# A change to a kernel

A Trainium2 kernel in Tile for eight cores. Each change is traced through the code before it is run; then its result is given, and at the end why.

## The inputs

From the reference program:

~~~python
kernel_name = 'mk_perceiver_d1_seqx_r4_216559'
~~~

The reference program's inputs, by name, type and shape, before any split over the cores:

~~~text
x: bfloat16 [1, 256, 512]
ctx_512: bfloat16 [1, 4096, 128]
L0_xattn_Wq: bfloat16 [2048, 512]
L0_xattn_w_kc_q: bfloat16 [16, 128, 384]
L0_xattn_w_kc_kv: bfloat16 [16, 128, 128]
L0_xattn_W_qr: bfloat16 [16, 384, 64]
L0_xattn_W_kr: bfloat16 [16, 128, 64]
L0_xattn_Wo: bfloat16 [512, 2048]
L0_attn_ln_w: bfloat16 [512]
L0_attn_ln_b: bfloat16 [512]
L0_attn_W_in: bfloat16 [512, 1536]
L0_attn_W_out: bfloat16 [512, 512]
L0_ffn_w1: bfloat16 [1408, 512]
L0_ffn_w2: bfloat16 [512, 1408]
L0_ffn_w3: bfloat16 [1408, 512]
~~~

## The kernel

This version passes the check below. Parts that the changes do not touch are left out, as marked.

~~~python
from contextlib import ExitStack
import numpy as np
import ml_dtypes
from concourse import mybir
import concourse.bass as bass
from concourse.mybir import AluOpType as A, ActivationFunctionType as AF, AxisListType as AX, EngineType as ET
BF = mybir.dt.bfloat16
F32 = mybir.dt.float32
G8 = [list(range(8))]
ALLAX = ("core_a", "core_b", "hbm")
MAGIC = 12582912.0
EPS = 1e-5
# ... lines 13 to 26 left out
def _tables():
# ... lines 28 to 30 left out
    inv = np.repeat(inv, 2)
# ... lines 32 to 39 left out
    inv = np.repeat(inv, 2)
# ... lines 41 to 48 left out
    ang = np.repeat(pos[:, None] * inv[None, :], 2, axis=1)
    C = np.ones((256, 2, 4, 32))
    C[..., :16] = np.cos(ang)[:, None, None, :]
    S = np.zeros((256, 2, 4, 16))
# ... lines 53 to 63 left out
def _consts():
    bf = ml_dtypes.bfloat16
    ident = np.eye(128, dtype=np.float32)
# ... lines 67 to 73 left out
    return np.concatenate([ident, sel.reshape(128, 256), i32, bones], axis=1).astype(bf)
def kernel(tc, ins, outs):
    nc = tc.nc
    V, S, P, T = nc.vector, nc.scalar, nc.gpsimd, nc.tensor
# ... lines 78 to 91 left out
    Win = ins["L0_attn_W_in"]
    Wout = ins["L0_attn_W_out"]
    lnw = ins["L0_attn_ln_w"]
    lnb = ins["L0_attn_ln_b"]
    w1, w2, w3 = ins["L0_ffn_w1"], ins["L0_ffn_w2"], ins["L0_ffn_w3"]
    out = outs[0]
    def mm(o, l, r, start=True, stop=True):
        return T.matmul(o, lhsT=l, rhs=r, start=start, stop=stop)
    with ExitStack() as stack, tc.sbuf_pool(name="sb", bufs=1) as sb, tc.sbuf_pool(name="wk", bufs=1) as wk, tc.manual_schedule():
# ... lines 101 to 104 left out
        wqn = sb.tile([128, 2, 512], BF, name="wqn")
        wkr = sb.tile([128, 2, 64], BF, name="wkr")
        wkcq_t = sb.tile([128, 2, 384], BF, name="wkcq_t")
        qtab = sb.tile([128, 3, 2, 256], BF, name="qtab")
        wqr = sb.tile([128, 3, 2, 64], BF, name="wqr")
        wkv_t = sb.tile([128, 2, 128], BF, name="wkv_t")
        wo_t = sb.tile([128, 4, 256], BF, name="wo_t")
        xr4 = sb.tile([128, 512], BF, name="xr4")
# ... lines 113 to 121 stand in the diff
        pid = nc.sync.partition_id()
        S.dma_start(out=kv[:], in_=ctx[0].rearrange("(p j) d -> p j d", j=4))
        S.dma_start(out=cst[:, 0:128], in_=d_cst[:, 0:128])
        nc.sync.dma_start(out=kvt[:].rearrange("p s j d -> p s (j d)"), in_=d_kvtab[bass.ds(pid, 1), :, :].rearrange("o p (s f) -> p (o s) f", s=2))
        nc.sync.dma_start(out=wqn[:], in_=Wq.rearrange("(h k) d -> k h d", h=2))
        nc.sync.dma_start(out=wkr[:], in_=Wkr.rearrange("h d r -> d h r"))
        for h in range(2):
# ... lines 129 to 134 stand in the diff
        bones = cst[:, 512:640]
        c512 = sb.tile([128, 1], BF, name="c512")
        V.memset(c512[:], 1.0 / 512.0)
        wmf = sb.tile([128, 2], F32, name="wmf")
        wmb = sb.tile([128, 2], BF, name="wmb")
        warm = sb.tile([128, 512], BF, name="warm")
        V.memset(warm[:], 0.0)
        onef = sb.tile([128, 128], F32, name="onef")
        V.memset(onef[:], 1.0)
        mhalf = sb.tile([128, 2], F32, name="mhalf")
        V.memset(mhalf[:], -0.5)
        magc = sb.tile([128, 1], F32, name="magc")
        V.memset(magc[:], MAGIC)
        wst = sb.tile([128, 4], F32, name="wst")
        V.memset(wst[:], 0.0)
        kvr = sb.tile([128, 4, 130], BF, name="kvr")
# ... lines 151 to 158 stand in the diff
        KV = [sb.tile([128, 8, 260], BF, name=f"KV{i}") for i in range(2)]
        KT = [sb.tile([128, 8, 256], BF, name=f"KT{i}") for i in range(2)]
        xc = sb.tile([128, 2, 512], BF, name="xc")
        hT = sb.tile([128, 4, 2, 128], BF, name="hT")
        wqT = sb.tile([128, 4, 2, 128], BF, name="wqT")
        qkT = sb.tile([128, 2, 256], BF, name="qkT")
        wqrT = sb.tile([128, 576], BF, name="wqrT")
        wkrT = sb.tile([128, 128], BF, name="wkrT")
        Wt = sb.tile([128, 2, 2, 3, 128], BF, name="Wt")
        RS = sb.tile([128, 256], F32, name="RS")
        D2 = sb.tile([128, 2, 128], F32, name="D2")
# ... lines 170 to 180 stand in the diff
        wp = sb.tile([128, 4, 1536], BF, name="wp")
        wop = sb.tile([128, 4, 512], BF, name="wop")
        wom = sb.tile([128, 4], BF, name="wom")
        bwr = sb.tile([128, 384], F32, name="bwr")
        lwT = sb.tile([128, 8], F32, name="lwT")
        brep = sb.tile([128, 4, 32], BF, name="brep")
        xcL = sb.tile([128, 128], F32, name="xcL")
# ... lines 188 to 194 left out
        KTR = sb.tile([128, 8, 128], BF, name="KTR")
        VR = sb.tile([128, 8, 128], BF, name="VR")
        fr = sb.tile([32, 8, 512], BF, name="fr")
        cc = stack.enter_context(tc.collective(
            replica_groups=G8, sems=13,
            shared_outs=[KT[0][:], KT[1][:], KV[0][:], KV[1][:], wsr[:], Q1[:], Q3[:], recv[:], KTR[:], VR[:], Q2[:], fr[:]]))
        incs = {}
        def send(k, dst, src, **kw):
            incs[k] = cc.remote_dma_broadcast_einops(dst, src, remote_sem=cc.sems[k], **kw)
        def wait(k, t):
            cc.wait_inc(cc.sems[k], incs[k], acquire=[t])
        px_ = stack.enter_context(tc.psum_pool(name="px", bufs=1))
        def X(shape, dt, nm):
            return px_.tile(shape, dt, name=nm, tag="X", bufs=2)
        def OA(shape, dt, nm):
            return px_.tile(shape, dt, name=nm, tag="OA", bufs=1)
        def OB(shape, dt, nm):
            return px_.tile(shape, dt, name=nm, tag="OB", bufs=1)
        def dummy(scr, n, cols=256):
            for _ in range(n):
                mm(scr[:, 0:cols], warm[:, 0:128], warm[:, 0:cols])
        with tc.psum_pool(name="ps", bufs=1) as ps:
            def SS(nm):
                return ps.tile([128, 2, 512], F32, name=nm, tag="S", bufs=2)
            def SB(nm):
                return ps.tile([128, 2, 1024], BF, name=nm, tag="S", bufs=2)
            scr = OA([128, 512], F32, "scr")
            dummy(scr, 8, 512)
# ... lines 223 to 229 left out
            S.copy(jx[:, 0:2], warm[:, 0:2])
            S.activation(jx[:], xt[:, 1, :], AF.Copy, accum_out=sx[:, 0:1])
            V.bn_stats(st[:], xt[:, 0, :])
            V.bn_aggr(mv[:], st[:])
            V.tensor_scalar(mu_1[:], sx[:, 0:1], 1.0 / 512.0, None, A.mult)
            V.tensor_scalar(xc[:, 0, :], xt[:, 0, :], mv[:, 0:1], None, A.subtract)
            V.tensor_scalar(xc[:, 1, :], xt[:, 1, :], mu_1[:], None, A.subtract)
            S.activation(jx[:], xc[:, 1, :], AF.Square, accum_out=sx[:, 1:2])
# ... lines 238 to 240 left out
            V.tensor_tensor(t1[:], kv[:], kvt[:, 0], A.mult)
            V.tensor_tensor(t2[:, :, 0:64], kv[:, :, 64:128], kvt[:, 1, :, 0:64], A.mult)
            V.tensor_tensor(t2[:, :, 64:128], kv[:, :, 0:64], kvt[:, 1, :, 64:128], A.mult)
            ph = [SB("ph"), SB("ph")]
            for i in range(2):
                for c in range(4):
                    T.transpose(ph[i][:, 0, c * 128:(c + 1) * 128], xc[:, i, c * 128:(c + 1) * 128], ident)
            S.copy(hT[:, :, 0, :], ph[0][:, 0, 0:512].rearrange("p (c k) -> p c k", c=4))
            V.tensor_copy(hT[:, :, 1, :], ph[1][:, 0, 0:512].rearrange("p (c k) -> p c k", c=4))
            V.tensor_tensor(kf, t1[:], t2[:], A.add)
            V.tensor_scalar(vv[:, 0:1], mv[:, 1:2], EPS, None, A.add)
            V.tensor_scalar(vv[:, 1:2], sx[:, 1:2], 1.0 / 512.0, EPS, A.mult, A.add)
            P.tensor_tensor(rs[:], vv[:], mhalf[:], A.pow)
            for i in range(2):
                P.tensor_scalar(D2[:, i, :], ident, rs[:, i:i + 1], None, A.mult)
            pw = [OB([128, 512], BF, "pw0"), X([128, 512], BF, "pw1")]
            for h in range(2):
                for c in range(4):
                    T.transpose(pw[h][:, c * 128:(c + 1) * 128], wqn[:, h, c * 128:(c + 1) * 128], ident)
            S.copy(wqT[:, :, 0, :], pw[0][:].rearrange("p (c k) -> p c k", c=4))
            V.tensor_copy(wqT[:, :, 1, :], pw[1][:].rearrange("p (c k) -> p c k", c=4))
            ptr = X([128, 512], BF, "ptr")
# ... lines 263 to 269 stand in the diff
            send(3, KV[1][:], kvr[:, 2:4, :].rearrange("p j d -> p (j d)"), repeat="R p f -> S p R f")
            wait(0, KT[0][:])
            wait(1, KV[0][:])
            wait(2, KT[1][:])
            wait(3, KV[1][:])
            pr = X([128, 512], BF, "pr")
            for c in range(3):
                T.transpose(pr[:, c * 128:(c + 1) * 128], wqr[:, c].rearrange("p h r -> p (h r)"), ident)
            T.transpose(pr[:, 384:512], wkr[:].rearrange("p h r -> p (h r)"), ident)
            V.tensor_copy(wqrT[:, 0:384], pr[:, 0:384])
            V.tensor_copy(wqrT[:, 384:576], pr[:, 0:192])
            V.tensor_copy(wkrT[:], pr[:, 384:512])
            pq = [SS("pq0"), SS("pq1")]
            for h in range(2):
# ... lines 284 to 290 stand in the diff
                        mm(tiles[h][:, c * 128:(c + 1) * 128], wqrT[64 * h:64 * h + 64, 192 * v + 128 * c:192 * v + 128 * c + 128], wkrT[64 * h:64 * h + 64, :])
            qcs = []
            def qbig(c):
                pb = SS("pb")
                for h in range(2):
                    mm(pb[:, 0, h * 256:(h + 1) * 256], wkcq_t[:, h, c * 128:(c + 1) * 128], qkT[:, h, :])
                qb = wk.tile([128, 2, 256], BF, name="qb", bufs=3)
                S.copy(qb[:].rearrange("p h q -> p (h q)"), pb[:, 0, :])
                qc = wk.tile([128, 2, 2, 256], BF, name="qc", bufs=3)
                for v in range(2):
                    eng = P if (c, v) == (0, 1) else V
                    eng.tensor_tensor(qc[:, v], qb[:], qtab[:, c, v:v + 1, :].broadcast_to([128, 2, 256]), A.mult)
                qcs.append(qc)
            pwt = [OB([128, 384], F32, "pwt0"), X([128, 384], F32, "pwt1")]
# ... lines 305 to 307 left out
            dummy(scr, 1)
            qbig(0)
            prs = X([128, 256], F32, "prs")
            mm(prs[:], onef[:], D2[:].rearrange("p i f -> p (i f)"))
            qbig(1)
            S.copy(RS[:], prs[:])
            pwt = [OB([128, 384], F32, "pwt2"), X([128, 384], F32, "pwt3")]
            wtil(1, pwt)
            qbig(2)
            for h in range(2):
                S.copy(Wt[:, h, 1].rearrange("p c d -> p (c d)"), pwt[h][:])
            dummy(scr, 5)
            pqt = [X([128, 256], F32, "pqt0"), OB([128, 256], F32, "pqt1")]
            order = [(0, 0), (1, 0), (1, 1), (2, 0), (2, 1), (0, 1)]
            for c, v in order:
                for h in range(2):
                    mm(pqt[h][:], Wt[:, h, v, c, :], qcs[c][:, v, h, :], start=(c == 0 and v == 0), stop=(c == 0 and v == 1))
            for h in range(2):
                V.tensor_tensor(qT[:, h, :], pqt[h][:], RS[:], A.mult)
            def later(out_, in_):
# ... lines 328 to 349 stand in the diff
                t, r = g // 8, g % 8
                s_ = SS("s_")
                for l in range(2):
                    mm(s_[:, l, :], KT[t][:, r, l * 128:(l + 1) * 128], qT[:].rearrange("p h q -> p (h q)"))
                pp = wk.tile([128, 2, 512], BF, name="pp", bufs=4)
                S.activation(pp[:], s_[:], AF.Exp)
                return pp
            def av(g, pp):
                t, r = g // 8, g % 8
                for l in range(2):
                    for k in range(4):
                        mm(po[k // 2][:, k % 2, 0:129], pp[:, l, k * 128:(k + 1) * 128],
                           KV[t][:, r, l * 130:l * 130 + 129], start=(g == 0 and l == 0 and k % 2 == 0), stop=(g == 15 and l == 1 and k % 2 == 1))
# ... lines 363 to 370 stand in the diff
            def wsum_b():
                wsum = late["ws"]
                pwx = X([128, 3], F32, "pwx")
                mm(pwx[:], onef[:], wsum[:])
                V.tensor_scalar(swb[:], pwx[:], 1.0 / (1408.0 * 512.0), EPS, A.mult, A.max)
                V.tensor_scalar(thp[:], swb[:], 0.5, None, A.mult)
                V.tensor_scalar(thn[:], swb[:], -0.5, None, A.mult)
            def M_m():
                pwm = X([128, 2], F32, "pwm")
                for h in range(2):
                    for j in range(4):
                        mm(pwm[:, h:h + 1], wo_t[:, j, h * 128:(h + 1) * 128], c512[:], start=(j == 0), stop=(j == 3))
                V.tensor_copy(wmf[:], pwm[:])
                V.tensor_copy(wmb[:], wmf[:])
            def M_a(h):
                pw_ = X([128, 512], BF, "pw_")
                for j in range(4):
                    T.transpose(pw_[:, j * 128:(j + 1) * 128], wo_t[:, j, h * 128:(h + 1) * 128], ident)
                woT = wk.tile([128, 512], BF, name="woT", bufs=2)
                V.tensor_scalar(woT[:], pw_[:], wmf[:, h:h + 1], None, A.subtract)
                late["woT", h] = woT
            def M_b(h):
                pm = X([128, 512], F32, "pm")
                mm(pm[:], wkv_t[:, h, :], late["woT", h][:])
                if h:
                    V.tensor_copy(M[:, h, :], pm[:])
                else:
                    S.copy(M[:, h, :], pm[:])
            def M_c():
                pmm = X([128, 2], F32, "pmm")
# ... lines 401 to 418 stand in the diff
                n = 128 * ns
                ka = wk.tile([128, 256], F32, name="ka", bufs=2)
                kb = wk.tile([128, 8, 8, 2], F32, name="kb", bufs=2)
                s0 = src[:, o:o + n]
                sv = s0.rearrange("p (s i w) -> p s i w", s=4 * ns, w=2)
                tv = rtab[:, 256 + c0 // 2:256 + c0 // 2 + n // 2].rearrange("p (s i w) -> p s i w", s=4 * ns, w=2)
                V.tensor_tensor(ka[:, 0:n], s0, rtab[:, c0:c0 + n], A.mult)
                V.tensor_tensor(kb[:, 0:4 * ns, :, 0], sv[:, :, 0:8, 1], tv[:, :, :, 0], A.mult)
                V.tensor_tensor(kb[:, 0:4 * ns, :, 1], sv[:, :, 0:8, 0], tv[:, :, :, 1], A.mult)
                kav = ka[:, 0:n].rearrange("p (s f) -> p s f", s=4 * ns)
                if rr is None:
                    dv = dst.rearrange("p (s f) -> p s f", s=4 * ns)
                    V.tensor_tensor(dv[:, :, 0:16], kav[:, :, 0:16], kb[:, 0:4 * ns].rearrange("p s i w -> p s (i w)"), A.add)
                    V.tensor_copy(dv[:, :, 16:32], kav[:, :, 16:32])
                else:
# ... lines 434 to 449 stand in the diff
                if b == 3:
                    S.activation(wp[:, b, :], win[:, b, :], AF.Copy, scale=lwT[:, b:b + 1])
                else:
                    V.tensor_scalar(wp[:, b, :], win[:, b, :], lwT[:, b:b + 1], None, A.mult)
            def side_x():
                st2 = wk.tile([128, 6], F32, name="st2")
                V.bn_stats(st2[:], xr4[:])
                V.bn_aggr(mux[:], st2[:])
                for c in range(4):
                    sl = slice(32 * c, 32 * c + 32)
                    V.tensor_scalar(xcL[sl, :], xr4[sl, c * 128:(c + 1) * 128], mux[sl, 0:1], None, A.subtract)
                V.tensor_scalar(xcN[:], xr4[0:32, :], mux[0:32, 0:1], None, A.subtract)
            def side_wout():
                sm = wk.tile([128, 4], F32, name="sm_")
                jk = jx
                for b in range(4):
                    V.tensor_scalar(jk[:], wout[:, b, :], 0.0, 0.0, A.add, A.add, accum_out=sm[:, b:b + 1])
                nmw = wk.tile([128, 4], F32, name="nmw")
                V.tensor_scalar(nmw[:], sm[:], 1.0 / 512.0, None, A.mult)
                V.tensor_copy(wom[:], nmw[:])
                for b in range(4):
                    V.tensor_scalar(wop[:, b, :], wout[:, b, :], nmw[:, b:b + 1], None, A.subtract)
            def wsum_r():
# ... lines 473 to 483 stand in the diff
                    pps.append(scores(g + 2))
                av(g, pps[g])
                for f in sides.get(g, []):
                    f()
            for h in range(2):
                V.reciprocal(rden[:, h, :], po[h][:, :, 128])
            for qt in range(2):
                S.activation(ctxN[:, 2 * qt, :], po[0][:, qt, 0:128], AF.Copy, scale=rden[:, 0, qt:qt + 1])
                V.tensor_scalar(ctxN[:, 2 * qt + 1, :], po[1][:, qt, 0:128], rden[:, 1, qt:qt + 1], None, A.mult)
            pct = [X([128, 256], BF, "pct0"), X([128, 256], BF, "pct1")]
            for qt in range(2):
                for h in range(2):
                    T.transpose(pct[qt][:, h * 128:(h + 1) * 128], ctxN[:, 2 * qt + h, :], ident)
            V.tensor_copy(ctxT[:, 0:2, :].rearrange("p k d -> p (k d)"), pct[0][:])
            S.copy(ctxT[:, 2:4, :].rearrange("p k d -> p (k d)"), pct[1][:])
            pM = [SS("pM0"), SS("pM1")]
            pmn = X([128, 2], F32, "pmn")
            for qt in range(2):
                for h in range(2):
                    mm(pM[qt][:, 0, :], ctxT[:, 2 * qt + h, :], M[:, h, :], start=(h == 0), stop=(h == 1))
                for h in range(2):
                    mm(pmn[:, qt:qt + 1], ctxT[:, 2 * qt + h, :], Mm[:, h:h + 1], start=(h == 0), stop=(h == 1))
            V.tensor_copy(par[:, 0, 0:512], pM[0][:, 0, :])
            S.copy(par[:, 1, 0:512], pM[1][:, 0, :])
            V.tensor_copy(par[:, :, 512], pmn[:])
# ... lines 509 to 517 stand in the diff
                T.transpose(px[:, j * 128:(j + 1) * 128], qo[:, j * 176:j * 176 + 128], ident)
            for j in range(4):
# ... lines 520 to 525 stand in the diff
            def LT(nm):
                return X([128, 130], F32, nm)
            scr = B("D", [128, 512], F32, "scr2")
            L1 = LT("L1")
            R1 = OA([128, 512], F32, "R1")
            for qt in range(2):
                mm(L1[:, 128:129], sel4[:, qt, :], recv[:, qt, 512:513], start=(qt == 0), stop=(qt == 1))
            for c in range(4):
                for qt in range(2):
                    mm(L1[32 * c:32 * c + 32, 0:128], sel4[:, qt, 0:32], recv[:, qt, c * 128:(c + 1) * 128], start=(qt == 0), stop=(qt == 1))
            for qt in range(2):
# ... lines 537 to 562 stand in the diff
            V.transpose(KTs[:], kf2[:])
# ... lines 564 to 571 stand in the diff
            qTs = wk.tile([128, 128], BF, name="qTs")
            V.transpose(qTs[:], qf[:])
            send(10, Q2[:, 0:8, :], sA[:], repeat="R (u a) f -> S (R a) u f", sizes={"a": 16})
            send(11, Q2[:, 8:11, :], sB[:], repeat="R (u a) f -> S (R a) u f", sizes={"a": 16})
            wait(8, KTR[:])
            wait(9, VR[:])
            wait(5, Q1[:])
            wait(6, Q3[:])
            wait(10, Q2[:, 0:8, :])
            wait(11, Q2[:, 8:11, :])
            xrc = sb.tile([128, 128], F32, name="xrc")
            xrh = sb.tile([128, 128], BF, name="xrh")
            xrl = sb.tile([128, 128], BF, name="xrl")
            rx1 = wk.tile([128, 1], F32, name="rx1")
            x1c = wk.tile([128, 128], F32, name="x1c")
# ... lines 587 to 603 stand in the diff
            pS = [B("B", [128, 256], F32, "pS0"), B("C", [128, 256], F32, "pS1"), OB([128, 256], F32, "pS2"), OA([128, 256], F32, "pS3")]
            for hh in range(4):
                for g in range(4):
                    sl = slice(32 * g, 32 * g + 32)
                    mm(pS[hh][sl, :].rearrange("p (r t) -> p r t", r=8), qTs[sl, 32 * hh:32 * hh + 32], KTR[sl, :, 32 * hh:32 * hh + 32])
# ... lines 609 to 623 stand in the diff
            V.tensor_tensor(Dq[:], i32x4[:, 0:32].unsqueeze(1).broadcast_to([128, 4, 32]), rd[:].unsqueeze(2).broadcast_to([128, 4, 32]), A.mult)
            pC = B("C", [128, 128], F32, "pC")
            pRD = LT("pRD")
            mm(pRD[:, 0:128], bones, Dq[:].rearrange("p h q -> p (h q)"))
            RDs = wk.tile([128, 128], F32, name="RDs")
            V.tensor_copy(RDs[:], pRD[:, 0:128])
            for hh in range(4):
                for i in range(2):
                    for g in range(4):
                        mm(pC[32 * g:32 * g + 32, 32 * hh:32 * hh + 32], VR[:, 2 * g + i, 32 * hh:32 * hh + 32], PTs[:, hh, i, 32 * g:32 * g + 32], start=(i == 0), stop=(i == 1))
            c2T = wk.tile([128, 4, 32], BF, name="c2T")
            V.tensor_tensor(c2T[:].rearrange("p h q -> p (h q)"), pC[:], RDs[:], A.mult)
            L2 = LT("L2")
            for hh in range(4):
                for c in range(4):
                    mm(L2[32 * c:32 * c + 32, 128:129], c2T[:, hh, :], wom[:, hh:hh + 1], start=(hh == 0), stop=(hh == 3))
            for hh in range(4):
                for c in range(4):
                    mm(L2[32 * c:32 * c + 32, 0:128], c2T[:, hh, :], wop[:, hh, c * 128:(c + 1) * 128], start=(hh == 0), stop=(hh == 3))
            for w in range(2):
                for hh in range(4):
                    for c in range(4):
                        mm(R2[w][32 * c:32 * c + 32, :], c2T[:, hh, :], wop[:, hh, w * 256:(w + 1) * 256], start=False, stop=(hh == 3))
            x2c = wk.tile([128, 128], F32, name="x2c")
            V.tensor_tensor(x2c[:], L2[:, 0:128], xrc[:], A.add)
# ... lines 649 to 674 stand in the diff
            pA = [OA([128, 192], F32, "pA0"), B("B", [128, 160], F32, "pA1")]
            UU = ((0, 6), (6, 11))
            for pz, Qz, u0, u1 in ((pB, Q3, 0, 11), (pA[0], Q1, 0, 6), (pA[1], Q1, 6, 11)):
                for b in range(4):
                    for g in range(4):
                        mm(pz[32 * g:32 * g + 32, :].rearrange("p (u s a) -> p u s a", u=u1 - u0, s=2), xqT[:, b, :],
# ... lines 681 to 694 stand in the diff
            S.copy(pBs[:], pB[:])
            th = wk.tile([128, 352], F32, name="th")
# ... lines 697 to 724 stand in the diff
            tq2 = th
            hq = wk.tile([128, 352], BF, name="hq")
            V.tensor_scalar(tq2[:, 0:192], ub[:, 0:192], s2[:], MAGIC, A.mult, A.add)
            S.activation(tq2[:, 192:352], ub[:, 192:352], AF.Identity, bias=magc[:], scale=s2[:])
            for u0, u1 in UU:
                sl = slice(32 * u0, 32 * u1)
                V.tensor_scalar(hq[:, sl], tq2[:, sl], MAGIC, None, A.subtract)
                V.transpose(hqT[:, u0:u1, :].rearrange("p u t -> p (u t)"), hq[:, sl])
                for u in range(u0, u1):
                    for c in range(4):
                        mm(pO[32 * c:32 * c + 32, 0:128], hqT[:, u, :], Q2[:, u, c * 128:(c + 1) * 128], start=(u == 0), stop=(u == 10))
            fo = sb.tile([128, 128], BF, name="fo")
            V.scalar_tensor_tensor(fo[:], pO[:, 0:128], sh[:], x2f[:], A.mult, A.add)
            send(12, fr[:].rearrange("t r (c f) -> t r c f", c=4), fo[:], repeat="R (c t) f -> S t R c f", sizes={"c": 4})
            wait(12, fr[:])
            nc.sync.dma_start(out=out[0].rearrange("(r t) f -> t r f", r=8), in_=fr[:])
~~~

## The check

Each version is built for the chip and then run in the instruction-level simulator with its race detector on. The run must end, and the outputs must be finite and agree with the reference within bounds. A version can fail by a data race, a semaphore race, a deadlock, NaN or inf, wrong values, a read of memory that it has not written, or a refusal by the build. The simulator fills memory that was never written with NaN and refuses most reads of bytes that still belong to an earlier tile. Tile gives a tile its slot at its first write; tiles of one tag take their slots in the order in which the code first writes them, while other ready work may be reordered; a deadlock over slots is found when the kernel is built.

## Change 1, to the kernel above

~~~diff
--- before.py
+++ after.py
@@ -113,9 +113,9 @@
         rtab = sb.tile([128, 384], F32, name="rtab")
         win = sb.tile([128, 4, 1536], BF, name="win")
         wout = sb.tile([128, 4, 512], BF, name="wout")
-        lr = sb.tile([8, 128], BF, name="lr")
-        w1n = sb.tile([128, 6, 128], BF, name="w1n")
-        w3n = sb.tile([128, 6, 128], BF, name="w3n")
+        lr = sb.tile([128, 2, 4], BF, name="lr")
+        w1n = sb.tile([88, 2, 512], BF, name="w1n")
+        w3n = sb.tile([88, 2, 512], BF, name="w3n")
         w2n = sb.tile([128, 4, 176], BF, name="w2n")
         late = {}
         nc.sync.dma_start(out=xt[:], in_=x[0].rearrange("(p i) d -> p i d", i=2))
@@ -129,6 +129,9 @@
             nc.sync.dma_start(out=wqr[:, :, h, :], in_=Wqr[h].rearrange("(c p) r -> p c r", p=128))
         nc.sync.dma_start(out=wkcq_t[:], in_=wkcq.rearrange("h k q -> k h q"))
         nc.sync.dma_start(out=qtab[:], in_=d_qtab[:, :].rearrange("p (c s f) -> p c s f", c=3, s=2))
+        nc.sync.dma_start(out=w1n[:], in_=w1.rearrange("(i p) d -> p i d", p=88))
+        nc.sync.dma_start(out=w3n[:], in_=w3.rearrange("(i p) d -> p i d", p=88))
+        nc.sync.dma_start(out=w2n[:], in_=w2.rearrange("(j p) c -> p j c", p=128))
         ident = cst[:, 0:128]
         sel4 = cst[:, 128:384].rearrange("p (q c t) -> p q (c t)", q=2, c=4)
         i32x4 = cst[:, 384:512]
@@ -151,8 +154,6 @@
         V.memset(kvr[:, :, 128:130], 1.0)
         par = sb.tile([128, 2, 514], BF, name="par")
         V.memset(par[:, :, 513:514], 0.0)
-        P.memset(w1n[:, 5, :], 0.0)
-        P.memset(w3n[:, 5, :], 0.0)
         P4 = sb.tile([128, 128], F32, name="P4")
         kvTa = sb.tile([128, 256], BF, name="kvTa")
         kvTb = sb.tile([128, 256], BF, name="kvTb")
@@ -170,11 +171,11 @@
         qT = sb.tile([128, 2, 256], BF, name="qT")
         M = sb.tile([128, 2, 512], BF, name="M")
         Mm = sb.tile([128, 2], BF, name="Mm")
-        Q1 = sb.tile([128, 8, 4, 192], BF, name="Q1")
-        Q3 = sb.tile([128, 8, 4, 192], BF, name="Q3")
+        Q1 = sb.tile([128, 8, 4, 176], BF, name="Q1")
+        Q3 = sb.tile([128, 8, 4, 176], BF, name="Q3")
         Q2 = sb.tile([128, 11, 512], BF, name="Q2")
-        sn1 = sb.tile([128, 768], BF, name="sn1")
-        sn3 = sb.tile([128, 768], BF, name="sn3")
+        sn1 = sb.tile([128, 704], BF, name="sn1")
+        sn3 = sb.tile([128, 704], BF, name="sn3")
         sA = sb.tile([128, 512], BF, name="sA")
         sB = sb.tile([48, 512], BF, name="sB")
         swb = sb.tile([128, 3], F32, name="swb")
@@ -263,7 +264,7 @@
             for j in range(4):
                 T.transpose(ptr[:, j * 128:(j + 1) * 128], kvr[:, j, 0:128], ident)
             S.copy(kvTa[:], ptr[:, 0:256])
-            anchor = S.copy(kvTb[:], ptr[:, 256:512])
+            S.copy(kvTb[:], ptr[:, 256:512])
             send(0, KT[0][:], kvTa[:], repeat="R p f -> S p R f")
             send(1, KV[0][:], kvr[:, 0:2, :].rearrange("p j d -> p (j d)"), repeat="R p f -> S p R f")
             send(2, KT[1][:], kvTb[:], repeat="R p f -> S p R f")
@@ -284,7 +285,7 @@
                 for c in range(4):
                     mm(pq[h][:, 0, 0:256], wqT[:, c, h, :], hT[:, c, :, :], start=(c == 0), stop=(c == 3))
             V.tensor_copy(qkT[:, 0, :], pq[0][:, 0, 0:256])
-            S.copy(qkT[:, 1, :], pq[1][:, 0, 0:256])
+            anchor = S.copy(qkT[:, 1, :], pq[1][:, 0, 0:256])
             def wtil(v, tiles):
                 for c in range(3):
                     for h in range(2):
@@ -328,22 +329,14 @@
                 i = nc.sync.dma_start(out=out_, in_=in_)
                 tc.add_manual_dep(i.ins, anchor.ins.name, SYNC, reason="after kv")
                 return i
-            for wn, w in ((w1n, w1), (w3n, w3)):
-                for c in range(4):
-                    later(wn[32 * c:32 * c + 32, 0:5, :], w[0:160, c * 128:(c + 1) * 128].rearrange("(k h) f -> h k f", h=32))
-                    later(wn[32 * c:32 * c + 16, 5, :], w[160:176, c * 128:(c + 1) * 128])
-            later(w2n[:], w2.rearrange("(j p) c -> p j c", p=128))
-            for c in range(4):
-                later(xr4[32 * c:32 * c + 32, :], x[0, bass.ds(pid * 32, 32), :])
+            later(xr4[:].rearrange("(c t) f -> c t f", c=4), x[0, bass.ds(pid * 32, 32), :].unsqueeze(0).broadcast_to([4, 32, 512]))
             later(wo_t[:], Wo.rearrange("(j p) c -> p j c", p=128))
             later(wkv_t[:], wkckv.rearrange("h k d -> k h d"))
-            later(lr[0:4, :].rearrange("q (c f) -> q c f", c=4), lnw.rearrange("(c q f) -> q c f", c=4, q=4))
-            later(lr[4:8, :].rearrange("q (c f) -> q c f", c=4), lnb.rearrange("(c q f) -> q c f", c=4, q=4))
-            for g in range(4):
-                later(wout[32 * g:32 * g + 32], Wout[128 * g:128 * g + 128, :].rearrange("(hh dh) f -> dh hh f", dh=32))
+            later(wout[:], Wout.rearrange("(j p) f -> p j f", p=128))
+            later(lr[:, 0, :], lnw.rearrange("(p b) -> p b", b=4))
+            later(lr[:, 1, :], lnb.rearrange("(p b) -> p b", b=4))
             later(cst[:, 128:640], d_cst[:, 128:640])
-            for c in range(4):
-                later(win[32 * c:32 * c + 32], Win[128 * c:128 * c + 128, :].rearrange("(b f) n -> f b n", b=4))
+            later(win[:], Win.rearrange("(p b) n -> p b n", b=4))
             later(rtab[:], d_rtab[bass.ds(pid, 1), :, :].rearrange("o p f -> (o p) f"))
             po = [OA([128, 2, 256], F32, "poA"), OB([128, 2, 256], F32, "poB")]
             def scores(g):
@@ -363,8 +356,8 @@
             thp = wk.tile([128, 3], F32, name="thp")
             thn = wk.tile([128, 3], F32, name="thn")
             def wsum_a():
-                V.tensor_reduce(wst[:, 0:1], w1n[:].rearrange("p i d -> p (i d)"), AX.X, A.add, apply_absolute_value=True)
-                V.tensor_reduce(wst[:, 1:2], w3n[:].rearrange("p i d -> p (i d)"), AX.X, A.add, apply_absolute_value=True)
+                V.tensor_reduce(wst[0:88, 0:1], w1n[:].rearrange("p i d -> p (i d)"), AX.X, A.add, apply_absolute_value=True)
+                V.tensor_reduce(wst[0:88, 1:2], w3n[:].rearrange("p i d -> p (i d)"), AX.X, A.add, apply_absolute_value=True)
                 V.tensor_reduce(wst[:, 2:3], w2n[:].rearrange("p j c -> p (j c)"), AX.X, A.add, apply_absolute_value=True)
                 send(4, wsr[:], wst[:], repeat="R p f -> S p R f")
                 wait(4, wsr[:])
@@ -401,18 +394,22 @@
                 for h in range(2):
                     mm(pmm[:, h:h + 1], wkv_t[:, h, :], wmb[:, h:h + 1])
                 V.tensor_copy(Mm[:], pmm[:])
-            def quant(wn, k):
+            def quant(wn, k, np_):
                 n = wn.shape[1] * wn.shape[2]
                 wf = wn[:].rearrange("p i d -> p (i d)")
-                qa = wk.tile([128, 768], BF, name="qa", bufs=1)
-                qb2 = wk.tile([128, 768], BF, name="qb2", bufs=1)
-                V.tensor_scalar(qa[:, 0:n], wf, thp[:, k:k + 1], None, A.is_gt)
-                V.tensor_scalar(qb2[:, 0:n], wf, thn[:, k:k + 1], None, A.is_lt)
-                qo = wk.tile([128, 768], BF, name="qo", bufs=2)
-                V.tensor_tensor(qo[:, 0:n], qa[:, 0:n], qb2[:, 0:n], A.subtract)
+                qa = wk.tile([128, 1024], BF, name="qa", bufs=1)
+                qo = wk.tile([128, 1024], BF, name="qo", bufs=2)
+                V.tensor_scalar(qa[0:np_, 0:n], wf, thp[0:np_, k:k + 1], None, A.is_gt)
+                V.tensor_scalar(qo[0:np_, 0:n], wf, thn[0:np_, k:k + 1], None, A.is_lt)
+                V.tensor_tensor(qo[0:np_, 0:n], qa[0:np_, 0:n], qo[0:np_, 0:n], A.subtract)
                 late["qo", k] = qo
             def q13(k, sn, Qd, sem):
-                V.transpose(sn[:].rearrange("p (b k t) -> p k b t", b=4, k=6), late["qo", k][:].rearrange("p (k b f) -> p k b f", k=6, b=4))
+                qo = late["qo", k]
+                px = X([128, 4, 176], BF, "px")
+                for i in range(2):
+                    for b in range(4):
+                        T.transpose(px[:, b, 88 * i:88 * i + 88], qo[0:88, i * 512 + b:(i + 1) * 512:4], ident[0:88, 0:88])
+                V.tensor_copy(sn[:], px[:].rearrange("p c f -> p (c f)"))
                 send(sem, Qd[:].rearrange("p r b f -> p r (b f)"), sn[:], repeat="R p f -> S p R f")
             def rope(src, c0, dst, ns, rr=None, bias=None, o=None):
                 o = c0 if o is None else o
@@ -434,16 +431,14 @@
                     V.tensor_tensor(kav[:, :, 0:16], kav[:, :, 0:16], kb[:, 0:4 * ns].rearrange("p s i w -> p s (i w)"), A.add)
                     V.scalar_tensor_tensor(dst, ka[:, 0:n], rr, bias, A.mult, A.add)
             def win_a():
-                pl = X([128, 8], BF, "pl")
-                T.transpose(pl[:], lr[:], ident[0:8, 0:8])
-                V.tensor_copy(lwT[:], pl[:])
-                V.tensor_copy(brep[:], lwT[:, 4:8].unsqueeze(2).broadcast_to([128, 4, 32]))
+                V.tensor_copy(lwT[:].rearrange("p (s b) -> p s b", s=2), lr[:])
+                V.tensor_copy(brep[:], lr[:, 1, :].unsqueeze(2).broadcast_to([128, 4, 32]))
             def win_b():
                 pbw = X([128, 384], F32, "pbw")
                 for b in range(4):
                     for g in range(4):
-                        mm(pbw[32 * g:32 * g + 32, :], brep[:, b, :],
-                           win[:, b, :].rearrange("p (s g f) -> p s g f", s=3, g=4)[:, :, g, :], start=(b == 0), stop=(b == 3))
+                        mm(pbw[32 * g:32 * g + 32, :].rearrange("p (s h f) -> p s h f", s=3, h=4), brep[:, b, :],
+                           win[:, b, :].rearrange("p (s h g f) -> p s h g f", s=3, h=4, g=4)[:, :, :, g, :], start=(b == 0), stop=(b == 3))
                 rope(pbw, 0, bwr[:, 0:256], 2)
                 V.tensor_copy(bwr[:, 256:384], pbw[:, 256:384])
             def win_c(b):
@@ -473,11 +468,11 @@
                 wsum = wk.tile([128, 3], F32, name="wsum")
                 V.tensor_reduce(wsum[:], wsr[:, :, 0:3].rearrange("p r f -> p f r"), AX.X, A.add)
                 late["ws"] = wsum
-            sides = {2: [wsum_a, side_x, lambda: P.tensor_copy(P4[:], i32x4)], 4: [M_m], 5: [lambda: M_a(0), lambda: M_a(1), wsum_r],
-                     6: [wsum_b, lambda: quant(w1n, 0), lambda: q13(0, sn1, Q1, 5)],
-                     8: [lambda: M_b(0), lambda: M_b(1), M_c, lambda: quant(w3n, 1), lambda: q13(1, sn3, Q3, 6)],
-                     10: [win_a], 11: [side_wout],
-                     13: [lambda: win_c(0), lambda: win_c(1), lambda: win_c(2)]}
+            sides = {0: [wsum_a], 2: [side_x, lambda: P.tensor_copy(P4[:], i32x4)], 3: [M_m, wsum_r], 4: [lambda: M_a(0), lambda: M_a(1)],
+                     5: [wsum_b, lambda: quant(w1n, 0, 88)], 6: [lambda: M_b(0), lambda: M_b(1), M_c],
+                     8: [lambda: q13(0, sn1, Q1, 5), lambda: quant(w3n, 1, 88)], 10: [win_a, side_wout],
+                     11: [lambda: q13(1, sn3, Q3, 6), lambda: win_c(0), lambda: win_c(1), lambda: win_c(2)],
+                     13: [win_b], 14: [lambda: quant(w2n, 2, 128)]}
             pps = [scores(0), scores(1)]
             for g in range(16):
                 if g + 2 < 16:
@@ -509,9 +504,8 @@
             send(7, recv[:], par[:], rearrange="R (S a) q f -> S (R a) q f")
             wait(7, recv[:])
             win_c(3)
-            win_b()
-            quant(w2n, 2)
             qo = late["qo", 2]
+            px_scr = OA([128, 512], F32, "pxs")
             px = OB([128, 512], BF, "pxa")
             px2 = X([48, 512], BF, "pxb")
             for j in range(4):
@@ -520,6 +514,7 @@
                 T.transpose(px2[:, j * 128:(j + 1) * 128], qo[:, j * 176 + 128:j * 176 + 176], ident)
             S.copy(sA[:], px[:])
             S.copy(sB[:], px2[:])
+            dummy(px_scr, 12)
         with tc.psum_pool(name="pt", bufs=1, reuse_waits="tile") as pt:
             def B(tag, shape, dt, nm):
                 return pt.tile(shape, dt, name=nm, tag=tag, bufs=1)
@@ -537,26 +532,25 @@
                 mm(R1[:], sel4[:, qt, :], recv[:, qt, 0:512], start=(qt == 0), stop=False)
             mm(R1[:], i32x4[0:32, :], xcN[:], start=False, stop=True)
             Yb = wk.tile([128, 128], BF, name="Yb")
-            V.tensor_tensor(Yb[:], L1[:, 0:128], xcL[:], A.add)
+            V.tensor_tensor(Yb[:].rearrange("p (b f) -> p f b", b=4), L1[:, 0:128].rearrange("p (f b) -> p f b", b=4), xcL[:].rearrange("p (f b) -> p f b", b=4), A.add)
             YT = wk.tile([128, 4, 32], BF, name="YT")
             V.transpose(YT[:].rearrange("p b t -> p (b t)"), Yb[:])
             L1s = wk.tile([128, 130], F32, name="L1s")
-            S.copy(L1s[:, 0:129], L1[:, 0:129])
             jq = wk.tile([128, 512], BF, name="jq")
             ss1 = wk.tile([128, 1], F32, name="ss1")
             S.activation(jq[:], R1[:], AF.Square, accum_out=ss1[:])
+            S.copy(L1s[:, 0:129], L1[:, 0:129])
             v2 = wk.tile([128, 2], F32, name="v2")
             rr = sb.tile([128, 2], F32, name="rr")
             V.tensor_scalar(v2[:, 0:1], ss1[:], (1.0 + EPS) / 512.0, EPS * EPS, A.mult, A.add)
-            V.tensor_scalar(v2[:, 1:2], ss1[:], 1.0 / 512.0, EPS, A.mult, A.add)
-            P.tensor_tensor(rr[:], v2[:], mhalf[:], A.pow)
+            P.tensor_tensor(rr[:, 0:1], v2[:, 0:1], mhalf[:, 0:1], A.pow)
             pK = OB([128, 128], F32, "pK")
             pVQ = B("A", [128, 2, 128], F32, "pVQ")
             for s, dst in ((1, pK[:]), (2, pVQ[:, 1, :]), (0, pVQ[:, 0, :])):
                 for b in range(4):
                     for g in range(4):
-                        mm(dst[32 * g:32 * g + 32, :], YT[:, b, :],
-                           wp[:, b, s * 512 + g * 128:s * 512 + g * 128 + 128], start=(b == 0), stop=(b == 3))
+                        mm(dst[32 * g:32 * g + 32, :].rearrange("p (h f) -> p h f", h=4), YT[:, b, :],
+                           wp[:, b, s * 512:(s + 1) * 512].rearrange("p (h g f) -> p h g f", h=4, g=4)[:, :, g, :], start=(b == 0), stop=(b == 3))
             kf2 = wk.tile([128, 128], BF, name="kf2")
             rope(pK, 128, kf2[:], 1, rr[:, 0:1], bwr[:, 128:256], 0)
             KTs = sb.tile([128, 128], BF, name="KTs")
@@ -564,8 +558,8 @@
             Vs = sb.tile([128, 128], BF, name="Vs")
             Vf = wk.tile([128, 128], F32, name="Vf")
             S.activation(Vf[:], pVQ[:, 1, :], AF.Copy, scale=rr[:, 0:1])
+            send(8, KTR[:], KTs[:], repeat="R p f -> S p R f")
             P.tensor_tensor(Vs[:], Vf[:], bwr[:, 256:384], A.add)
-            send(8, KTR[:], KTs[:], repeat="R p f -> S p R f")
             send(9, VR[:], Vs[:], repeat="R (u a) f -> S (R a) u f", sizes={"a": 16})
             qf = wk.tile([128, 128], BF, name="qf")
             rope(pVQ[:, 0, :], 0, qf[:], 1, rr[:, 0:1], bwr[:, 0:128], 0)
@@ -587,17 +581,13 @@
             mu1 = wk.tile([128, 1], F32, name="mu1")
             P.tensor_tensor(x1c[:], L1s[:, 0:128], xcL[:], A.add)
             P.tensor_tensor(mu1[:], L1s[:, 128:129], mux[:, 0:1], A.add)
+            V.tensor_scalar(v2[:, 1:2], ss1[:], 1.0 / 512.0, EPS, A.mult, A.add)
+            P.tensor_tensor(rr[:, 1:2], v2[:, 1:2], mhalf[:, 0:1], A.pow)
             P.tensor_scalar(rx1[:], rr[:, 1:2], 1.0, None, A.add)
             P.tensor_scalar(xrc[:], x1c[:], rx1[:], None, A.mult)
             P.tensor_copy(xrh[:], xrc[:])
             P.tensor_tensor(xrl[:], xrc[:], xrh[:], A.subtract)
-            dummy(scr, 4)
-            R2 = [B("A", [128, 256], F32, "R2a"), B("D", [128, 256], F32, "R2b")]
-            for c in range(4):
-                for lh in range(2):
-                    for ch in range(4):
-                        mm(R2[c // 2][32 * ch:32 * ch + 32, (c % 2) * 128:(c % 2) * 128 + 128], ident[:, 32 * c:32 * c + 32], (xrh, xrl)[lh][:],
-                           start=(c % 2 == 0 and lh == 0), stop=False)
+            dummy(scr, 10)
             nm = wk.tile([128, 4], F32, name="nm")
             den = wk.tile([128, 4], F32, name="den")
             Pn = wk.tile([128, 4, 256], BF, name="Pn")
@@ -609,15 +599,18 @@
             for hh in range(4):
                 V.tensor_reduce(nm[:, hh:hh + 1], pS[hh][:], AX.X, A.max, negate=True)
                 S.activation(Pn[:, hh, :].rearrange("p (i r a) -> p r i a", i=2, r=8), pS[hh][:].rearrange("p (r i a) -> p r i a", r=8, i=2), AF.Exp, bias=nm[:, hh:hh + 1], accum_out=den[:, hh:hh + 1])
+            R2 = [B("A", [128, 256], F32, "R2a"), B("D", [128, 256], F32, "R2b")]
+            for c in range(4):
+                for lh in range(2):
+                    for ch in range(4):
+                        mm(R2[c // 2][32 * ch:32 * ch + 32, (c % 2) * 128:(c % 2) * 128 + 128], ident[:, 32 * c:32 * c + 32], (xrh, xrl)[lh][:],
+                           start=(c % 2 == 0 and lh == 0), stop=False)
             PTs = wk.tile([128, 4, 2, 128], BF, name="PTs")
             pP = [X([128, 2, 2, 128], BF, "pP0"), B("B", [128, 2, 2, 128], BF, "pP1")]
             for hh in range(4):
                 for i in range(2):
                     T.transpose(pP[hh % 2][:, hh // 2, i, :], Pn[:, hh, i * 128:(i + 1) * 128], ident)
-                if hh % 2 == 0:
-                    V.tensor_copy(PTs[:, hh], pP[0][:, hh // 2])
-                else:
-                    S.copy(PTs[:, hh], pP[1][:, hh // 2])
+                V.tensor_copy(PTs[:, hh], pP[hh % 2][:, hh // 2])
             rd = wk.tile([128, 4], F32, name="rd")
             V.reciprocal(rd[:], den[:])
             Dq = wk.tile([128, 4, 32], BF, name="Dq")
@@ -649,26 +642,26 @@
             amx = wk.tile([128, 2], F32, name="amx")
             ss2 = wk.tile([128, 2], F32, name="ss2")
             jq2 = wk.tile([128, 512], BF, name="jq2")
-            for w in range(2):
-                V.tensor_reduce(amx[:, w:w + 1], R2[w][:], AX.X, A.max, apply_absolute_value=True)
-            for w in range(2):
-                S.activation(jq2[:, w * 256:(w + 1) * 256], R2[w][:], AF.Square, accum_out=ss2[:, w:w + 1])
+            V.tensor_reduce(amx[:, 0:1], R2[0][:], AX.X, A.max, apply_absolute_value=True)
+            S.activation(jq2[:, 0:256], R2[0][:], AF.Square, accum_out=ss2[:, 0:1])
+            V.tensor_reduce(amx[:, 1:2], R2[1][:], AX.X, A.max, apply_absolute_value=True)
+            S.activation(jq2[:, 256:512], R2[1][:], AF.Square, accum_out=ss2[:, 1:2])
             am_ = wk.tile([128, 1], F32, name="am_")
             V.tensor_scalar(am_[:], amx[:, 0:1], amx[:, 1:2], EPS * EPS ** 0.5, A.max, A.max)
             rc = wk.tile([128, 1], F32, name="rc")
             V.reciprocal(rc[:], am_[:])
             tq = wk.tile([128, 128], F32, name="tq")
             V.tensor_scalar(tq[:], x2c[:], rc[:], 127.0, A.mult, A.mult)
-            xq = wk.tile([128, 128], BF, name="xq")
-            V.tensor_scalar(xq[:], tq[:], MAGIC, MAGIC, A.add, A.subtract)
-            xqT = wk.tile([128, 4, 32], BF, name="xqT")
-            V.transpose(xqT[:].rearrange("p b t -> p (b t)"), xq[:])
             vs2 = wk.tile([128, 1], F32, name="vs2")
             V.tensor_scalar(vs2[:], ss2[:, 0:1], ss2[:, 1:2], 1.0 / 512.0, A.add, A.mult)
+            xq = wk.tile([128, 128], BF, name="xq")
+            V.tensor_scalar(xq[:].rearrange("p (b f) -> p f b", b=4), tq[:].rearrange("p (f b) -> p f b", b=4), MAGIC, MAGIC, A.add, A.subtract)
             vs3 = wk.tile([128, 1], F32, name="vs3")
             V.tensor_scalar(vs3[:], vs2[:], EPS, None, A.add)
             rs2 = wk.tile([128, 1], F32, name="rs2")
             P.tensor_tensor(rs2[:], vs3[:], mhalf[:, 0:1], A.pow)
+            xqT = wk.tile([128, 4, 32], BF, name="xqT")
+            V.transpose(xqT[:].rearrange("p b t -> p (b t)"), xq[:])
             scr = OA([128, 512], F32, "scr3")
             dummy(scr, 6)
             pB = OB([128, 352], F32, "pB")
@@ -681,14 +674,20 @@
                            Qz[:, 2 * g:2 * g + 2, b, 16 * u0:16 * u1].rearrange("p s (u a) -> p u s a", a=16), start=(b == 0), stop=(b == 3))
             am1 = wk.tile([128, 1], F32, name="am1")
             V.tensor_scalar(am1[:], am_[:], rs2[:], EPS, A.mult, A.max)
-            sab = wk.tile([128, 2], F32, name="sab")
-            V.tensor_scalar(sab[:], swb[:, 0:2], am1[:], 1.0 / 127.0, A.mult, A.mult)
             hsa = wk.tile([128, 1], F32, name="hsa")
-            V.tensor_scalar(hsa[:], sab[:, 0:1], 0.5, None, A.mult)
-            kk = wk.tile([128, 1], F32, name="kk")
-            V.tensor_tensor(kk[:], hsa[:], sab[:, 1:2], A.mult)
+            V.tensor_scalar(hsa[:], swb[:, 0:1], am1[:], 0.5 / 127.0, A.mult, A.mult)
+            sb_ = wk.tile([128, 1], F32, name="sb_")
+            V.tensor_scalar(sb_[:], swb[:, 1:2], am1[:], 1.0 / 127.0, A.mult, A.mult)
             mu2 = wk.tile([128, 1], F32, name="mu2")
             V.tensor_tensor(mu2[:], mu1[:], L2[:, 128:129], A.add)
+            kk = wk.tile([128, 1], F32, name="kk")
+            V.tensor_tensor(kk[:], hsa[:], sb_[:], A.mult)
+            ik = wk.tile([128, 1], F32, name="ik")
+            V.reciprocal(ik[:], kk[:])
+            ek = wk.tile([128, 1], F32, name="ek")
+            P.tensor_scalar(ek[:], ik[:], EPS / 127.0, None, A.mult)
+            kw = wk.tile([128, 1], F32, name="kw")
+            P.tensor_tensor(kw[:], kk[:], swb[:, 2:3], A.mult)
             x2f = wk.tile([128, 128], F32, name="x2f")
             P.tensor_scalar(x2f[:], x2c[:], mu2[:], None, A.add)
             pBs = wk.tile([128, 352], F32, name="pBs")
@@ -697,28 +696,28 @@
             ab = wk.tile([128, 352], F32, name="ab")
             ub = wk.tile([128, 352], F32, name="ub")
             ah = wk.tile([128, 2], F32, name="ah")
-            for w, (u0, u1) in enumerate(UU):
-                sl = slice(32 * u0, 32 * u1)
-                S.activation(th[:, sl], pA[w][:], AF.Tanh, scale=hsa[:])
-                V.tensor_tensor(ab[:, sl], pA[w][:], pBs[:, sl], A.mult)
-                V.scalar_tensor_tensor(ub[:, sl], th[:, sl], 1.0, ab[:, sl], A.add, A.mult)
-                V.tensor_reduce(ah[:, w:w + 1], ub[:, sl], AX.X, A.max, apply_absolute_value=True)
+            SL = [slice(32 * u0, 32 * u1) for u0, u1 in UU]
+            for w in range(2):
+                S.activation(th[:, SL[w]], pA[w][:], AF.Tanh, scale=hsa[:])
+            for w in range(2):
+                V.tensor_tensor(ab[:, SL[w]], pA[w][:], pBs[:, SL[w]], A.mult)
+            for w in range(2):
+                V.scalar_tensor_tensor(ub[:, SL[w]], th[:, SL[w]], 1.0, ab[:, SL[w]], A.add, A.mult)
+            for w in range(2):
+                V.tensor_reduce(ah[:, w:w + 1], ub[:, SL[w]], AX.X, A.max, apply_absolute_value=True)
             ah4 = wk.tile([128, 2, 4], F32, name="ah4")
             V.tensor_tensor(ah4[:], ah[:].unsqueeze(2).broadcast_to([128, 2, 4]),
                             bones.rearrange("p (g t) -> p g t", g=4)[:, :, 0].unsqueeze(1).broadcast_to([128, 2, 4]), A.mult)
             pmx = B("C", [128, 8], F32, "pmx")
             mm(pmx[:], P4[:], ah4[:].rearrange("p w g -> p (w g)"))
-            mx = wk.tile([128, 1], F32, name="mx")
-            V.tensor_reduce(mx[:], pmx[:], AX.X, A.max)
+            j8 = wk.tile([128, 8], F32, name="j8")
             km = wk.tile([128, 1], F32, name="km")
-            V.tensor_scalar(km[:], mx[:], kk[:], EPS, A.mult, A.max)
-            rk = wk.tile([128, 1], F32, name="rk")
-            V.reciprocal(rk[:], km[:])
+            V.tensor_scalar(j8[:], pmx[:], 1.0 / 127.0, ek[:], A.mult, A.max, accum_out=km[:])
             s2 = wk.tile([128, 1], F32, name="s2")
-            V.tensor_scalar(s2[:], rk[:], kk[:], 127.0, A.mult, A.mult)
+            V.reciprocal(s2[:], km[:])
             hqT = wk.tile([128, 11, 32], BF, name="hqT")
             sh = wk.tile([128, 1], F32, name="sh")
-            P.tensor_scalar(sh[:], km[:], swb[:, 2:3], 1.0 / 127.0, A.mult, A.mult)
+            P.tensor_tensor(sh[:], km[:], kw[:], A.mult)
             pO = LT("pO")
             scr = B("D", [128, 512], F32, "scr4")
             dummy(scr, 10)
~~~

### Trace

1. Hunks in order.
- Tiles: `lr` becomes [128,2,4]; `w1n`, `w3n` become [88,2,512].
- w1, w3 and w2 loads move to the head of the sync queue; two `P.memset` go.
- `Q1`, `Q3` rows shrink to 176, `sn1`, `sn3` to 704.
- `anchor` moves to the `qkT` copy.
- The `later` list is rewritten: one broadcast load of `xr4`, new layouts of `lr`, `wout`, `win`.
- `wsum_a` reduces 88 partitions; `quant` takes `np_` and works in place; `q13` uses PE transposes through tag X.
- `win_a`, `win_b` and `sides` are re-ordered; `px_scr` on tag OA gets 12 dummies.
- Tail: strided `Yb` and `xq`, new head order in pK/pVQ, R2 after the softmax, `PTs` on Vector, a new scale chain with `accum_out=km`.

2. Weight coverage. `w1.rearrange("(i p) d -> p i d", p=88)` gives 2×88 = 176 rows of 512, all of `w1n`. The removed memsets covered a padding block that no longer exists. `wst[0:88, 0:1]` leaves rows 88 to 127 at the zero of `V.memset(wst[:], 0.0)`, so the send and `onef` sum read written bytes.

3. Does `quant` read a stale or unwritten part? For k=0, np_=88, n=1024: `qa[0:88]` and `qo[0:88]` are written whole, then `qo = qa - qo` at identical addresses. One element is read before its own slot is written, and the streams do not shift, so in place is sound. For k=2, n=704 on 128 partitions; the last later read is column 3*176+176 = 704. `qo` has two slots: k=0 written at g=5 and read at g=8, k=1 at g=8 and read at g=11, k=2 at g=14 takes k=0's slot after its reader.

4. `q13` by hand. i=0, b=0 reads columns 0,4,...,508: 128 of them. i=1, b=3 reads 515,...,1023: 128, inside the 1024 written. The output is [128,88] at element b*176+88*i: even starts, even counts, so each pair in the bf16 transpose is an aligned word. The tile is 704*2 = 1408 bytes, one bank. Identity is 88×88 and input starts at partition 0. `sn` [128,704] matches 4*176 of `Qd`. Partition p, block b now holds d = 4p+b.

5. Does the activation side match d = 4p+b? `xq` column 32b+f holds `tq` column 4f+b. The 32×32 transpose puts it on partition 32c+f, and that element is d = 128c+4f+b = 4(32c+f)+b. Equal. `Yb` uses the same permutation; `win` is `"(p b) n -> p b n"`, and `lr[:, 0, :]` is lnw[4p+b], so `win_c` scales the right row. `brep` takes lnb from `lr[:, 1, :]` in the same order. All three agree.

6. Head order. pK's row group g takes columns h*128+g*32+f, so its head is 4h+g. `win_b` makes the bias with the same indices: 3*4*32 = 384 outputs. `wout` row is 128j+p with p = 32g+dh, head 4j+g; `c2T[:, hh, :]` contracts that row. The attention works per (g, hh) and does not care which head that is.

7. Order of the new `sides`. wsum_a at 0, wsum_r at 3, wsum_b at 5, then `quant` reads `thp`. M_m at 3, M_a at 4, M_b at 6. win_a at 10 before win_c at 11 and win_b at 13; win_c(3) follows later. Every `late` key is set before use. Could `wait(4)` block all cores at once? Each core's send(4) needs three reductions of weights loaded at the head of the queue, and no peer's send(4) is in the way.

8. `anchor` now waits on the `qkT` copy. Its inputs are hT and wqT, loaded before any `later` DMA; no `later` load feeds it. No cycle.

9. PSUM slots. OA runs scr, poA, pxs, R1, pS3, scr3, pA0. poA's last reader is `ctxN`, written before `pxs` is first written by `dummy(px_scr, 12)`; pxs precedes R1. A runs pVQ, then R2a: pVQ is read by `Vf` and the qf rope, both ahead of R2. D runs scr2, R2b, scr4. B runs pS0, pP1, pA1. X runs L1, pP0, pRD, L2, pO, each older tile read in time. R2 still clears each quadrant on c%2==0, lh==0, and the other columns find clear bits.

10. Scale chain. Old: km = max(mx·kk, EPS), s2 = 127·kk/km, sh = km·swb2/127. New: `ek` = EPS/(127·kk) and km' = max(mx/127, ek), with s2 = 1/km' and sh = km'·kk·swb2. These are equal. `accum_out` with a second op of max should fold by max; the `side_wout` use with add is the sum case. The entries are nonnegative and ek is positive, so a zero start would not disturb it. kk stays above about 1e-25, and its reciprocal is finite. `hsa` and `sb_` reproduce the old halves. The Pool operands `kk`, `ik`, `km`, `kw` are all in SBUF.

11. `rr[:, 1:2]` is now written after the waits; its first reader `rx1` follows it, and rope and Vf read only `rr[:, 0:1]`, written earlier. `L1s` is copied before the Pool adds read it.

12. The `xr4` load: `xr4[:].rearrange("(c t) f -> c t f", c=4)`, with dim 0 stepping 32 rows, dim 1 one row. The source needs its zero step, so the two sides cannot fold into one 128-row dim by themselves. The Trainium skill's page on DMA warns that an SBUF-side pattern whose non-leading dim steps whole partitions mis-addresses on the chip, though it builds. Taken flat, row 32c+t gets x row t, as the old four loads gave. Taken as on the chip, t would walk inside partition 32c and most rows of `xr4` would stay unwritten before `V.bn_stats(st2[:], xr4[:])`. The passing code has SBUF patterns that split partitions, `"R (c t) f -> S t R c f"` on `fo`, but through the collective's own builder, which may cut them. Whether the simulator or the lowering uses the flat meaning is not shown by the printed lines. This is the one open place.

13. Space. Q1 and Q3 give back 2048 bytes and `sn` 256; `w1n` and `w3n` add 1024; `qa` plus two `qo` equal the old four 1536-byte buffers. No growth.

14. Weighing: layouts, slots, orders and algebra all close. The riskiest access is the `xr4` broadcast load, whose flat reading matches `xcL[sl, :]`; if the simulator models the chip's addressing, unwritten rows of `xr4` would be met first. No other fault stands, so a pass is the more likely result, with that reserve.

Verdict before the run: it passes the check (chance of passing: 66 in 100).

### Result

The version read memory that it had not written, or went out of bounds.

~~~text
concourse.bass_interp.WorkerFailure: Worker process crashed during simulation: 1 (exit code 1), 2 (exit code 1), 3 (exit code 1), 4 (exit code 1), 5 (exit code 1), 7 (exit code 1), 8 (exit code 1)
Worker 1 raised ValueError: xr4_113: access pattern [[16384, 4], [1, 16384]] at element offset 0, with 2-byte elements, spans bytes [0, 32768) of each partition, counted from the tensor's first byte there, but the tensor's bytes there are [0, 1024). On trn2 a run past the end does not wrap into the next partition: it lands on whatever is allocated after the tensor in the same one. Keep the access inside the tensor, or allocate one tensor that covers the whole range
(The other workers' errors are in this exception's `raised`, and on stderr.)
~~~

## Trying a fix

Step 12 found it: the message's [[16384, 4], [1, 16384]] is the destination of the `xr4` broadcast load, with t walked inside partition 32c over 32768 bytes, where a row holds 1024. Give each c its own 32-partition DMA, with t in dim 0.

~~~diff
--- before.py
+++ after.py
@@ -330,5 +330,6 @@
                 tc.add_manual_dep(i.ins, anchor.ins.name, SYNC, reason="after kv")
                 return i
-            later(xr4[:].rearrange("(c t) f -> c t f", c=4), x[0, bass.ds(pid * 32, 32), :].unsqueeze(0).broadcast_to([4, 32, 512]))
+            for c in range(4):
+                later(xr4[32 * c:32 * c + 32, :], x[0, bass.ds(pid * 32, 32), :])
             later(wo_t[:], Wo.rearrange("(j p) c -> p j c", p=128))
             later(wkv_t[:], wkckv.rearrange("h k d -> k h d"))
~~~

Each load now steps 32 partitions in dim 0 and stays inside 1024 bytes, and the four cover all 128 rows of `xr4` with the rows of x that the kernel before the change gave them. No space is added. The remaining risk is a fault hidden so far: the fold of `accum_out=km` by max, or the re-ordered `sides` and PSUM tags. The layouts checked by hand agree, so a pass is likely. Chance of passing: 85 in 100.

The patched version passed the check.

The run confirms that four loads of 32 partitions cure the fault, and that no second fault stopped the rest of the change in the check; the patched version was not run on a chip. The patch gives up only the merging of the `xr4` loads into one DMA. The other hunks passed together, so none is proven alone, and the printed lines show no other `later` load that needs the same mending.

## Why change 1 failed

The deciding rule is in the message and on the Trainium skill's DMA page: an SBUF-side DMA pattern takes its partition from dim 0 alone, later steps stay in that partition, and a run past the row's end does not wrap. Before the change, each of four loads had its 32 partitions in dim 0. On a chip the merged load would put data in unrelated bytes of SBUF and leave most rows of `xr4` unloaded.

The trace in hindsight. Step 12 found the place, quoted the load and named the rule, but left it as "the one open place", saying that whether the simulator or the lowering uses the flat meaning is not shown. The skill page had settled the chip's meaning, and the check is of a chip build. The length of the run inside a partition was not compared with the row's bytes. Step 14 then let the flat reading, which is not the chip's, carry the forecast of a pass.

Step 14 also expected unwritten rows to be met first if the simulator models the chip's addressing; the run stopped earlier, on the bounds of the access itself.

Step 1 puts the w1, w3 and w2 loads at the head of the sync queue, and step 7 repeats it. In the code they come last of the early loads, after the `qtab` load, though ahead of every `later` load; this does not bear on the failure.

Step 2 calls the block that the removed memsets zeroed a padding block. Block 5 was only half padding: in each group of 32 partitions the first 16 then took rows 160 to 175 of the weights. The new layout loads those rows too, so this changes nothing in the outcome.

Step 8's "no `later` load feeds it" is right, but its cause is loosely put: hT comes from xt and wqT from `wqn`, both loaded before `later` is defined. Step 10's "should fold by max" quotes no rule; the patched version keeps that line and passes the check, which settles nothing for the chip.

To carry over. On the SBUF side of a `dma_start`, source or destination, only dim 0 moves partitions; a destination walked through a DGE shape register is exempt. So for any pattern that splits the partition axis, as when loads into partition blocks of one tile are merged, check that the later dims, stepped or contiguous, are not meant to change partition and stay inside the tile's row.
